# A change to a kernel

A Trainium2 kernel in raw Bass. Each change is traced through the code before it is run; then its result is given, and at the end why.

## The inputs

From the reference program:

~~~python
kernel_name = 'mk_hybrid_d1_jaxref_r4_0f58e4'
~~~

The reference program's inputs, by name, type and shape:

~~~text
L0_attn_a_x: float32 [32, 512, 256]
L0_attn_a_ln1_g: float32 [256]
L0_attn_a_ln1_b: float32 [256]
L0_attn_a_w_qkv: float32 [256, 768]
L0_attn_a_b_qkv: float32 [768]
L0_attn_a_w_out: float32 [256, 256]
L0_attn_a_b_out: float32 [256]
L0_attn_a_ln2_g: float32 [256]
L0_attn_a_ln2_b: float32 [256]
L0_attn_a_w1: float32 [256, 1024]
L0_attn_a_b1: float32 [1024]
L0_attn_a_w2: float32 [1024, 256]
L0_attn_a_b2: float32 [256]
L0_attn_b_Wq: float32 [256, 256]
L0_attn_b_bq: float32 [256]
L0_attn_b_Wk: float32 [256, 256]
L0_attn_b_bk: float32 [256]
L0_attn_b_Wv: float32 [256, 256]
L0_attn_b_bv: float32 [256]
L0_attn_b_Wo: float32 [256, 256]
L0_attn_b_bo: float32 [256]
L0_ffn_expert_embeddings: float32 [8, 256]
L0_ffn_first_linear: float32 [8, 512, 256]
L0_ffn_second_linear: float32 [8, 256, 512]
~~~

## The kernel

This version passes the check below. Parts that the changes do not touch are left out, as marked.

~~~python
from contextlib import ExitStack
import concourse.bass as bass
from concourse import mybir
F32 = mybir.dt.float32
F32R = mybir.dt.float32r
BF16 = mybir.dt.bfloat16
U32 = mybir.dt.uint32
ACT = mybir.ActivationFunctionType
ALU = mybir.AluOpType
AX = mybir.AxisListType
P = 128
NB, T, C = 32, 512, 256
TT = T // P
CT = C // P
NH, HD = 16, 16
NPAIR = NH // 2
# ... lines 17 to 19 left out
KPAD = BUCKET + T
NE, TOPK, EI = 8, 2, 512
# ... lines 22 to 30 left out
        for name, bank in jobs:
# ... lines 32 to 37 left out
        bank, k = self.of[job]
# ... lines 39 to 41 left out
class Chain:
    def __init__(self, sem, engine, per, passed):
        self.sem, self.engine, self.per, self.passed, self.n, self.i = sem, engine, per, passed, 0, 0
    def start(self, i):
        self.i, self.n = i, 0
    def link(self, ins):
        self.n += 1
        assert self.n <= self.per, "more links than per"
        ins.then_inc(self.sem, 1)
        self.engine.wait_ge(self.sem, self.i * self.per + self.n)
    def end(self):
        assert self.n == self.per, f"links: {self.n}, per: {self.per}"
def apart(engine, passed):
    engine.sem_inc(passed, 1)
# ... lines 56 to 68 left out
def stack(sp, QS, KS, kcol, parts, bounce, S, i):
# ... lines 70 to 75 left out
    for blk, (q, k) in enumerate((("q_hi", "k_hi"), ("q_hi", "k_lo"), ("q_lo", "k_hi"))):
        for e in range(2):
            to = 3 * HD * e + HD * blk
            by_head = {n: bounce[n[0]][n.endswith("lo") * 1].rearrange("(a e d) n -> e d a n", e=2, d=HD)[e] for n in (q, k)}
            sp.dma_start(QS[to:to + HD, e::2, :].bitcast(F32), by_head[q]).then_inc(S["stacked"], 16)
            sp.dma_start(KS[to:to + HD, :, kcol:kcol + T].bitcast(F32), by_head[k]).then_inc(S["stacked"], 16)
def statistics(nc, chain, src, st, mv, ready):
    for t in range(TT):
        ins = nc.vector.bn_stats(st[:, t, :], src[:, t, :])
    chain.link(ins)
    apart(chain.engine, chain.passed)
# ... lines 87 to 92 stand in the diff
    for t in range(TT):
        ins = engine.tensor_scalar(dst[:, t, :], src[:, t, :], mv[:, t, 0:1], rs[:, t:t + 1],
                                      ALU.subtract, ALU.mult)
    return ins
def transposes(nc, dst, src, c, ident):
    for t in range(TT):
        ins = nc.tensor.transpose(dst[:, t * P:(t + 1) * P], src[:, t, c * P:(c + 1) * P], ident[:])
# ... lines 100 to 105 left out
    b["idx"] = sb("idx", [P, TOPK * TT], U32)
    return b
TOP_LINKS, WEIGHT_LINKS, RANK_LINKS = 11, 5, 2 + 8 + 3
# ... lines 109 to 111 left out
def take_logits(nc, dve, b, J, bank, full, free, n):
    k = J.bank("logit")
    dve.wait_ge(full[k], J.turn(n, "logit"))
    nc.vector.tensor_copy(b["lg"][:], bank[k][:, 0:TT * NE].rearrange("p (t e) -> p t e", e=NE)).then_inc(free[k], 1)
    dve.wait_ge(free[k], J.drained(n, "logit"))
def route_top(nc, link, b, w, k):
    V = nc.vector
    src, eq, o, m, pm = (b["lg2"] if k else b["lg"]), b["eq"], b["o"], b["m"], b["pm"]
# ... lines 120 to 126 left out
def route_gap(nc, b, S):
    nc.vector.tensor_tensor(b["gap"][:], b["m"][:, 1, :], b["m"][:, 0, :], ALU.subtract).then_inc(S["gap_ready"], 1)
def route_weights(nc, dve, link, b, S, i):
    V = nc.vector
# ... lines 131 to 139 left out
def route_ranks(nc, dve, link, b, w, J, bank, full, free, n, S, i, tab, part=None):
    V = nc.vector
    o, p, rank, slot, r, s, kept, prod = (b[k] for k in ("o", "p", "rank", "slot", "r", "s", "kept", "prod"))
    cum = J.bank("cum")
    if part in (None, 0):
        dve.wait_ge(full[cum], J.turn(n, "cum"))
        link(V.tensor_tensor(rank[:], bank[cum][:, 0:TT * NE].rearrange("p (t e) -> p t e", e=NE),
                             b["carry"][:].unsqueeze(1).broadcast_to([P, TT, NE]), ALU.add))
        V.tensor_tensor(b["carry"][:], bank[cum][:, TT * NE:TT * NE + NE], b["carry"][:], ALU.add).then_inc(free[cum], 1)
        link(V.tensor_tensor(slot[:], rank[:], w["base"][:], ALU.add))
    for k in range(TOPK):
        if part in (None, k + 1):
            for what, dst in ((rank, r), (slot, s)):
                link(V.tensor_tensor(prod[:], o[:, k, :, :], what[:], ALU.mult))
                link(V.tensor_reduce(dst[:, k, :], prod[:], AX.X, ALU.add))
    if part in (None, 2):
        link(V.tensor_scalar(kept[:], r[:], 1.0, None, ALU.is_ge))
        link(V.scalar_tensor_tensor(kept[:], r[:], float(CAP), kept[:], ALU.is_le, ALU.mult))
        link(V.tensor_scalar(r[:], kept[:], -BIG, BIG, ALU.mult, ALU.add))
        V.tensor_tensor(tab["w"][:, bass.ds(i * TOPK * TT, TOPK * TT)].rearrange("p (k t) -> p k t", t=TT),
                        p[:], kept[:], ALU.mult)
        V.tensor_tensor(b["idx"][:].rearrange("p (k t) -> p k t", t=TT), s[:], r[:], ALU.add).then_inc(S["idx_ready"], 1)
# ... lines 162 to 168 left out
def count_picks(nc, pe, b, w, J, bank, full, free, S, i, turn=None):
    n = J.bank("cum")
    pe.wait_ge(free[n], J.turn(i if turn is None else turn, "cum"))
# ... lines 172 to 178 left out
def logits(nc, pe, zT, wr, J, bank, full, free, i, passed=None):
    n = J.bank("logit")
    pe.wait_ge(free[n], J.turn(i, "logit"))
# ... lines 182 to 192 left out
    nc.gpsimd.tensor_copy(tab["idx"][:, bass.ds(i * TOPK * TT, TOPK * TT)], b["idx"][:])
# ... lines 194 to 205 left out
        ins = nc.tensor.matmul(bank[n][0:width, 0:C], VT[:, c, lo:lo + width], wv[:, c, :], start=c == 0, stop=c == CT - 1)
    ins.then_inc(full[n], 1)
def project(nc, pe, XT, lo, w, m, J, bank, full, free, i):
    n = J.bank(("qk", m))
    pe.wait_ge(free[n], J.turn(i, ("qk", m)))
    for c in range(CT):
        ins = nc.tensor.matmul(bank[n][:], w[:, c, m * P:(m + 1) * P], XT[:, c, lo:lo + T], start=c == 0, stop=c == CT - 1)
    ins.then_inc(full[n], 1)
PARTS = (("q_hi", "q_lo", 0), ("q_hi", "q_lo", 1), ("k_hi", "k_lo", 0), ("k_hi", "k_lo", 1))
def high_parts(nc, act, parts, bqk, J, bank, full, S, i):
    for m, (hi, _, c) in enumerate(PARTS):
        n = J.bank(("qk", m))
        act.wait_ge(full[n], J.turn(i, ("qk", m)))
        nc.scalar.activation(parts[hi][:, c, :], bank[n][:], ACT.Identity, bias=bqk[:, m:m + 1]).then_inc(S["hi_ready"], 1)
def low_parts(nc, dve, parts, bqk, J, bank, free, S, i):
    for m, (hi, lo, c) in enumerate(PARTS):
        n = J.bank(("qk", m))
        dve.wait_ge(S["hi_ready"], 4 * i + m + 1)
# ... lines 224 to 252 left out
def semaphore(nc, used, name):
    used.append(nc.alloc_semaphore(name))
    return used[-1]
def banks(nc, ctx, used, prefix):
    return ([ctx.enter_context(nc.psum_tensor(f"{prefix}_bank{n}", [P, 512], F32)) for n in range(8)],
            [semaphore(nc, used, f"{prefix}_full{n}") for n in range(8)],
            [semaphore(nc, used, f"{prefix}_free{n}") for n in range(8)])
def sems(nc, used, prefix, names):
    return {n: semaphore(nc, used, f"{prefix}_{n}") for n in names.split()}
# ... lines 262 to 264 left out
def load_all(engine, sem, loads):
    for dst, src in loads:
        engine.dma_start(dst, src).then_inc(sem, 16)
# ... lines 268 to 283 left out
def after(engine, sem, value):
    if not isinstance(value, int) or value > 0:
        engine.wait_ge(sem, value)
def stack_half(sp, QS, KS, half, bounce, sem, kcol=0):
    by_head = {k: v.rearrange("s (f a e d) n -> s f e d a n", f=2, e=2, d=HD) for k, v in bounce.items()}
    for blk, (q, k) in enumerate(((0, 0), (0, 1), (1, 0))):
        for e in range(2):
            to = 3 * HD * e + HD * blk
            sp.dma_start(QS[to:to + HD, 8 * half + e:8 * half + 8:2, :].bitcast(F32), by_head["q"][q, half, e]).then_inc(sem, 16)
            sp.dma_start(KS[to:to + HD, 4 * half:4 * half + 4, kcol:kcol + T].bitcast(F32), by_head["k"][k, half, e]).then_inc(sem, 16)
HALF_DMAS = 12
NKT, QW = 5, 3 * BUCKET
def queries_of(kt):
    q0, q1 = max(0, P * kt - BUCKET), min(T, P * kt + 2 * BUCKET)
# ... lines 298 to 308 stand in the diff
    on_banks += [(("f1", m), 7) for m in range(FT)] + [(("f2", q), 5 + q) for q in range(2)]
    JM = Turns(on_banks)
    AT = {job: u for u, job, _ in MISC}
    JS = Turns([(("s", k), 2 + k % 2) for k in range(TT * NPAIR)])
    JA = Turns([(("st", u), u % 2) for u in range(STEPS)])
# ... lines 314 to 318 left out
    def sb(name, shape, dt=F32):
        return ctx.enter_context(nc.sbuf_tensor("l_" + name, shape, dt))
    bank, full, free = banks(nc, ctx, used, "l")
# ... lines 322 to 332 left out
    st = {k: sb("st" + k, [P, TT, 6]) for k in "FOC"}
    mv = {k: sb("mv" + k, [P, TT, 2]) for k in "FOC"}
# ... lines 335 to 337 left out
    hT = sb("hT", [P, CT, KPAD])
    parts = [sb(f"parts{n}", [P, 2, T], F32R) for n in range(2)]
    QS, KS = ([sb(f"{n}{p}", [P, heads, width], F32R) for p in range(2)] for n, heads, width in
              (("QS", NH, T), ("KS", NPAIR, KPAD)))
    VP = [sb(f"VP{p}", [P, NKT, NH, 2 * HD]) for p in range(2)]
    nm, mT = sb("nm", [P, TT, NH]), sb("mT", [NH // 2, T], F32R)
# ... lines 344 to 346 left out
    nT = sb("nT", [P, CT, T])
    y, res, z = sb("y", [P, TT, C]), sb("res", [P, TT, C]), sb("z", [P, TT, C])
    G = [parts[m // 2][:, m % 2, :].bitcast(F32) for m in range(4)]
# ... lines 350 to 356 stand in the diff
    bounce, bounced = d["bounce"], [S["bounced0"], S["bounced1"]]
    stacked, m_in = [S["stacked0"], S["stacked1"]], [S["m_in0"], S["m_in1"]]
    def mat(m):
# ... lines 360 to 371 left out
    CLEARED = 16 * (NE * CAP // T)
    block = ctx.enter_context(nc.Block())
    @block.sync
# ... lines 375 to 381 stand in the diff
        def row_of_maxima(f, buf, s):
            sp.dma_start(QS[buf][STACK:STACK + 1, 8 * f:8 * f + 8, :].bitcast(F32), mT[:, :].bitcast(F32)).then_inc(m_in[f], 16)
        def drained(n, job):
            sp.wait_ge(free[JM.bank(job)], JM.drained(n, job))
            apart(sp, S["sp_passed"])
        def bounce_part(n, m):
            drained(n, ("qk", m))
            sp.dma_start(bounce["qk"[m // 2]][:, (m % 2) * P:(m % 2 + 1) * P, :].rearrange("s p n -> p s n"),
                         parts[m % 2][:].bitcast(F32)).then_inc(bounced[m % 2], 16)
        def period(i, p, on_now):
            n = i + 2
            if "C" in on_now:
                for q in range(2):
                    drained(n - 1, ("f2", q))
                sp.dma_start(rows(d["x1"], i - 2), res[:]).then_inc(S["x1_out"], 16)
# ... lines 397 to 400 left out
            if "A" in on_now:
                drained(n, ("mT", 1))
                row_of_maxima(1, p, i)
            if "F" in on_now:
                sp.wait_ge(S["t0_ready"], i + 3)
                apart(sp, S["sp_passed"])
                sp.dma_start(rows(d["x2"], i + 2), x[:]).then_inc(S["t0_out"], 16)
            if "O" in on_now:
                if isinstance(i, int) and i == 1:
                    sp.wait_ge(S["cleared"], CLEARED)
# ... lines 411 to 417 left out
                sp.dma_start(res[:], rows(a["x"], i - 1)).then_inc(S["x_again"], 16)
            if "F" in on_now:
                if not isinstance(i, int) or i + 3 < NB:
                    sp.wait_ge(S["hh_ready"], i + 3)
# ... lines 422 to 424 left out
                    sp.dma_start(x[:], rows(a["x"], i + 3)).then_inc(S["x_in"], 16)
# ... lines 426 to 434 left out
                stack_half(sp, QS[p], KS[p], 0, bounce, stacked[0], BUCKET)
            if "S" in on_now:
                drained(n, ("mT", 0))
# ... lines 438 to 441 left out
        sp.wait_ge(S["cleared"], CLEARED)
        for k in range(2):
            sp.wait_ge(bounced[k], 32 * NB)
    @block.gpsimd
# ... lines 446 to 451 stand in the diff
        chain_f = Chain(S["poolF_own"], pool, 5, S["pool_passed"])
        chain_r = Chain(S["poolR_own"], pool, 1, S["pool_passed"])
        chain_o = Chain(S["poolO_own"], pool, 1, S["pool_passed"])
        chain_c = Chain(S["poolC_own"], pool, 1, S["pool_passed"])
        pool.wait_ge(S["weights"], LOADED)
        def everywhere(bias):
            return bias[:].unsqueeze(1).broadcast_to([P, TT, C])
        def period(i, p, on_now):
            if "C" in on_now:
                chain_c.start(i - 2)
                root(nc, pool, chain_c.link, mv["C"], rs["C"], rt["C"], half, S["statsC"], i - 1, S["rstdC"], S["pool_passed"])
            if "F" in on_now:
                chain_f.start(i + 2)
                pool.wait_ge(S["statsF"], i + 3)
# ... lines 466 to 473 left out
                V.tensor_tensor(r[:, 1, :], u[:, 1, :], half[:], ALU.pow).then_inc(S["rstdF"], 1)
# ... lines 475 to 477 left out
            if "O" in on_now:
# ... lines 479 to 484 left out
                V.tensor_tensor(res[:], res[:], y[:], ALU.add).then_inc(S["res_ready"], 1)
            if "C" in on_now:
                send_rows(nc, pool, z, b, d, S, i - 2, tab)
            if isinstance(i, int) and i == 1:
                pool.wait_ge(S["cleared"], CLEARED)
        periods(pool, period)
    @block.scalar
    def _(act):
        A = nc.scalar
        act.wait_ge(S["weights"], LOADED)
        act.wait_ge(S["consts"], 1)
        def copy(n, job, dst, height=P, func=ACT.Copy, **more):
            k = JM.bank(job)
            act.wait_ge(full[k], JM.turn(n, job))
            A.activation(dst, bank[k][0:height, :], func, **more).then_inc(free[k], 1)
        def period(i, p, on_now):
            n = i + 2
            for u in range(STEPS + FT + 1):
                slot, e = u // 2, u % 2
                if "A" in on_now and u < STEPS:
# ... lines 505 to 508 left out
                    act.wait_ge(full[e], JA.turn(i, ("st", u)))
# ... lines 510 to 517 left out
                for c in range(CT):
# ... lines 519 to 522 left out
                    if u == AT["zT", c] and "C" in on_now:
                        copy(n, ("zT", c), nT[:, c, :])
                    if u == AT["h2T", c] and "O" in on_now:
                        copy(n, ("h2T", c), nT[:, c, :], func=ACT.Identity, bias=b2[:, c:c + 1], scale=g2[:, c:c + 1])
                for m in range(4):
                    if u == AT["qk", m] and "F" in on_now:
                        k = JM.bank(("qk", m))
                        after(act, bounced[m % 2], 16 * (2 * (i + 2) + m // 2))
                        act.wait_ge(full[k], JM.turn(n, ("qk", m)))
                        A.activation(parts[m % 2][:, 0, :], bank[k][:], ACT.Identity, bias=bqk[:, m:m + 1]).then_inc(S["hi_ready"], 1)
                if u in (12, 21, 31, 41) and "A" in on_now:
                    g = u // 10 - 1
                    if g == 0:
# ... lines 536 to 542 stand in the diff
                    m = u - STEPS
                    if m < 2 and "F" in on_now:
                        act.wait_ge(bounced[m], 32 * (i + 3))
                    copy(n, ("f1", m), G[m % 4], func=ACT.Gelu, bias=bf1[:, m:m + 1])
        periods(act, period)
    @block.vector
    def _(dve):
        V = nc.vector
# ... lines 551 to 561 stand in the diff
        dve.wait_ge(S["zeroed"], 2)
        for p in range(2):
            V.memset(VP[p][:, :, :, HD:HD + 1], 1.0)
        dve.wait_ge(S["weights"], LOADED)
# ... lines 566 to 570 left out
        V.tensor_scalar(bqk[:, 0:CT], bqk[:, 0:CT], HD ** -0.5, None, ALU.mult).then_inc(S["consts"], 1)
        dve.wait_ge(S["consts"], 1)
        def add_bias(i, p, q):
# ... lines 574 to 576 left out
            tiles = [t for t in (2 * q, 2 * q + 1) if t < NKT]
# ... lines 578 to 582 left out
        def period(i, p, on_now):
            n = i + 2
            for u in range(STEPS + FT + 1):
                for k in max_jobs(u) if "S" in on_now else ():
                    if k == 0 and "A" in on_now:
                        dve.wait_ge(full[JM.bank(("mT", 0))], JM.turn(n - 1, ("mT", 0)))
                    if k == 16 and "A" in on_now:
                        dve.wait_ge(full[JM.bank(("mT", 1))], JM.turn(n, ("mT", 1)))
# ... lines 591 to 594 left out
                for q in range(3):
                    if u == AT["v", q] and "S" in on_now:
                        add_bias(i, 1 - p, q)
                if "F" in on_now:
                    if u == 1:
# ... lines 600 to 609 stand in the diff
                        for t in range(TT):
                            ins = V.tensor_scalar(hh[:, t, :], x[:, t, :], rs["F"][:, 1, t:t + 1], None, ALU.mult)
                        ins.then_inc(S["hh_ready"], 1)
                    for m in range(4):
                        if u == AT["qk", m]:
                            at = JM.bank(("qk", m))
                            dve.wait_ge(S["hi_ready"], 4 * (i + 2) + m + 1)
                            V.scalar_tensor_tensor(parts[m % 2][:, 1, :], bank[at][:], bqk[:, m:m + 1],
                                                   parts[m % 2][:, 0, :].bitcast(F32), ALU.add, ALU.subtract).then_inc(free[at], 1)
                if "O" in on_now:
# ... lines 620 to 639 left out
                    if u == 24:
                        dve.wait_ge(S["rstdO"], i)
                        normalize(nc, y, h2, mv["O"], rs["O"][:, 0, :]).then_inc(S["h2_ready"], 1)
                    if u == STEPS + FT:
                        dve.wait_ge(S["res_ready"], i)
                        for q in range(2):
                            at = JM.bank(("f2", q))
                            dve.wait_ge(full[at], JM.turn(n, ("f2", q)))
                            V.tensor_tensor(res[:, 2 * q:2 * q + 2, :], bank[at][:].rearrange("p (t n) -> p t n", t=2),
                                            res[:, 2 * q:2 * q + 2, :], ALU.add).then_inc(free[at], 1)
                            dve.wait_ge(free[at], JM.drained(n, ("f2", q)))
                if "C" in on_now:
# ... lines 652 to 658 stand in the diff
                        normalize(nc, res, z, mv["C"], rs["C"][:, 0, :]).then_inc(S["z_ready"], 1)
                    if u == AT["logit"]:
                        take_logits(nc, dve, b, JM, bank, full, free, n)
                    if u in (AT["logit"], AT["logit"] + 1):
                        route_top(nc, chain_c.link, b, w, u - AT["logit"])
                    if u == AT["logit"] + 2:
                        route_gap(nc, b, S)
                    if u == AT["logit"] + 4:
                        route_weights(nc, dve, chain_c.link, b, S, i - 2)
                    if AT["cum"] <= u < AT["cum"] + 3:
                        route_ranks(nc, dve, chain_c.link, b, w, JM, bank, full, free, n, S, i - 2, tab, u - AT["cum"])
            if isinstance(i, int) and i == 1:
                dve.wait_ge(S["cleared"], CLEARED)
        periods(dve, period)
    @block.tensor
    def _(pe):
        M = nc.tensor
        open_banks(pe, free)
        pe.wait_ge(S["weights"], LOADED)
        pe.wait_ge(S["consts"], 1)
# ... lines 679 to 682 left out
        def scores(i, p, u):
# ... lines 684 to 686 left out
            pe.wait_ge(free[e], JA.turn(i, ("st", u)))
# ... lines 688 to 693 left out
        def products(i, p, slot):
# ... lines 695 to 699 left out
            for e in range(2):
                pe.wait_ge(free[e], JA.drained(i, ("st", 2 * slot + e)))
# ... lines 702 to 725 left out
        def extra(i, p, job):
# ... lines 727 to 732 left out
            if kind == "logit":
                drained(n, ("zT", 0), ("zT", 1))
# ... lines 735 to 813 left out
def phase_experts(nc, ctx, used, a, d, prefix):
# ... lines 815 to 822 left out
    def sb(name, shape, dt=F32):
        return ctx.enter_context(nc.sbuf_tensor(prefix + name, shape, dt))
    bank, full, free = banks(nc, ctx, used, prefix)
# ... lines 826 to 832 left out
    S = sems(nc, used, prefix, "ident x_in0 x_in1 w_in w_hi w_lo x_hi h_hi y_out0 y_out1 sp_passed pe_passed")
    x_in, y_out = ([S[n + str(p)] for p in range(2)] for n in ("x_in", "y_out"))
# ... lines 835 to 915 left out
        V = nc.vector
# ... lines 917 to 941 left out
    def _(pe):
# ... lines 943 to 945 left out
        def transpose_rows(n, p, arrived):
            pe.wait_ge(x_in[p], arrived)
# ... lines 948 to 981 left out
def fetch_rows(nc, pool, got, idx, d, S, tab, i, p, link):
    link(nc.gpsimd.tensor_copy(idx[p][:], tab["idx"][:, bass.ds(i * TOPK * TT, TOPK * TT)]))
    apart(pool, S["pool_passed"])
    for n in range(TOPK * TT):
        pool.indirect_dma_start(got[p][:, n, :], None, d["done"], bass.IndirectOffsetOnAxis(ap=idx[p][:, n:n + 1], axis=0),
                                bounds_check=NE * CAP - 1, oob_is_err=False).then_inc(S[f"got{p}"], 16)
def combine(nc, link, x, got, wt, tab, i):
    link(nc.vector.tensor_copy(wt[:], tab["w"][:, bass.ds(i * TOPK * TT, TOPK * TT)]))
    for k in range(TOPK):
        for t in range(TT):
            n = k * TT + t
            ins = nc.vector.scalar_tensor_tensor(x[:, t, :], got[:, n, :], wt[:, n:n + 1], x[:, t, :], ALU.mult, ALU.add)
        if k == 0:
            link(ins)
# ... lines 996 to 1006 stand in the diff
    JA = Turns([(("st", n), n % 2) for n in range(2 * UNITS)])
    JO = Turns([(("o", g), 5) for g in range(NG)])
    def sb(name, shape, dt=F32):
        return ctx.enter_context(nc.sbuf_tensor("b_" + name, shape, dt))
    bank, full, free = banks(nc, ctx, used, "b")
# ... lines 1012 to 1019 left out
    got = [sb(f"got{p}", [P, TOPK * TT, C]) for p in range(2)]
    idx = [sb(f"idx{p}", [P, TOPK * TT], U32) for p in range(2)]
    wt, t0, tT = sb("wt", [P, TOPK * TT]), sb("t0", [P, TT, C]), sb("tT", [P, CT, T])
    st = {k: sb("st" + k, [P, TT, 6]) for k in "FO"}
    mv = {k: sb("mv" + k, [P, TT, 2]) for k in "FO"}
# ... lines 1025 to 1027 left out
    QS, KS = ([sb(f"{n}{p}", [P, heads, T], F32R) for p in range(2)] for n, heads in (("QS", NH), ("KS", NPAIR)))
    VP = [sb(f"VP{p}", [P, TT, NH, 2 * HD]) for p in range(2)]
    nm, mT = sb("nm", [P, TT, NH]), [sb(f"mT{f}", [NH // 2, T], F32R) for f in range(2)]
    pr, oT = sb("pr", [P, 2, HG, T]), sb("oT", [P, NG, T])
    sums, on, nT = sb("sums", [P, TT, NH]), sb("on", [P, TT, C]), sb("nT", [P, CT, T])
# ... lines 1033 to 1039 stand in the diff
    bounce, bounced = d["bounce"], [S["bounced0"], S["bounced1"]]
    stacked, m_in, got_in = [S["stacked0"], S["stacked1"]], [S["m_in0"], S["m_in1"]], [S["got0"], S["got1"]]
    def mat(m):
        return m.rearrange("(c p) n -> p c n", p=P)
# ... lines 1044 to 1053 left out
    def m_row(sp, f, buf, s):
        sp.dma_start(QS[buf][ROWS:ROWS + 1, 8 * f:8 * f + 8, :].bitcast(F32), mT[f][:, :].bitcast(F32)).then_inc(m_in[f], 16)
    @block.sync
    def _(sp):
        load_all(sp, S["weights"], loads)
        sp.dma_start(x[:], rows(d["x1"], 0)).then_inc(S["x_in"], 16)
        sp.wait_ge(S["casts"], 64)
        def period(i, p, on_now):
            n = i + 2
            if "O" in on_now:
# ... lines 1064 to 1067 left out
                sp.dma_start(res[:], rows(d["x2"], i - 1)).then_inc(S["res_in"], 16)
# ... lines 1069 to 1072 left out
            if "F" in on_now:
                sp.wait_ge(S["combined"], i + 3)
                apart(sp, S["sp_passed"])
                sp.dma_start(rows(d["x2"], i + 2), x[:]).then_inc(S["x2_out"], 16)
                if not isinstance(i, int) or i + 3 < NB:
                    sp.wait_ge(S["t0_ready"], i + 3)
# ... lines 1079 to 1081 left out
                    sp.dma_start(x[:], rows(d["x1"], i + 3)).then_inc(S["x_in"], 16)
            if "A" in on_now:
                sp.wait_ge(free[JM.bank(("mT", 1))], JM.drained(n, ("mT", 1)))
                apart(sp, S["sp_passed"])
                m_row(sp, 1, p, i)
            if "F" in on_now:
                after(sp, stacked[1], 16 * HALF_DMAS * (i + 2))
                apart(sp, S["sp_passed"])
                for m in range(4):
                    sp.wait_ge(free[JM.bank(("qk", m))], JM.drained(n, ("qk", m)))
# ... lines 1092 to 1100 left out
            if "S" in on_now:
                sp.wait_ge(free[JM.bank(("mT", 0))], JM.drained(n, ("mT", 0)))
                apart(sp, S["sp_passed"])
                m_row(sp, 0, 1 - p, i + 1)
            if "O" in on_now:
# ... lines 1106 to 1108 left out
                sp.dma_start(rows(d["x3"], i - 1), res[:]).then_inc(S["x3_out"], 16)
# ... lines 1110 to 1112 left out
        for k in range(2):
            sp.wait_ge(bounced[k], 32 * NB)
    @block.gpsimd
# ... lines 1116 to 1130 stand in the diff
                chain_f.start(i + 2)
                root(nc, pool, chain_f.link, mv["F"], rs["F"], rt["F"], half, S["statsF"], i + 3, S["rstdF"], S["pool_passed"])
                pool.wait_ge(S["rstdF"], i + 3)
                apart(pool, S["pool_passed"])
                normalize_on(V, x, t0, mv["F"], rs["F"][:, 0, :]).then_inc(S["t0_ready"], 1)
            if "C" in on_now:
                issue_rows(nc, pool, z, b, d, S, i - 2, tab)
            if "F" in on_now and (not isinstance(i, int) or i + 3 < NB):
                fetch.start(i + 3)
                fetch_rows(nc, pool, got, idx, d, S, tab, i + 3, 1 - p, fetch.link)
            if "O" in on_now:
                pool.wait_ge(S["res_in"], 16 * i)
                apart(pool, S["pool_passed"])
                V.tensor_tensor(res[:], res[:], bo[:].unsqueeze(1).broadcast_to([P, TT, C]), ALU.add).then_inc(S["res_ready"], 1)
            if "C" in on_now:
                pool.wait_ge(S["sent"], 16 * TOPK * TT * (i - 1))
            if "O" in on_now:
                chain_o.start(i - 1)
                root(nc, pool, chain_o.link, mv["O"], rs["O"], rt["O"], half, S["statsO"], i, S["rstdO"], S["pool_passed"])
                pool.wait_ge(S["rstdO"], i)
                apart(pool, S["pool_passed"])
                normalize_on(V, res, z, mv["O"], rs["O"][:, 0, :]).then_inc(S["z_ready"], 1)
        periods(pool, period)
    @block.scalar
    def _(act):
        A = nc.scalar
        act.wait_ge(S["weights"], LOADED)
        act.wait_ge(S["consts"], 1)
        def copy(n, job, dst, height=P):
            k = JM.bank(job)
            act.wait_ge(full[k], JM.turn(n, job))
            A.activation(dst, bank[k][0:height, :], ACT.Copy).then_inc(free[k], 1)
        def copy_group(s, g):
            act.wait_ge(S["pv_done"], TT * (NG * s + g + 1))
            A.activation(oT[:, g, :], outputs[:], ACT.Copy).then_inc(free[5], 1)
        def period(i, p, on_now):
            n = i + 2
            for u in range(UNITS):
                slot = u // 2
                if "A" in on_now:
                    if u % 2 == 0:
                        after(act, S["pv_done"], NG * TT * i + slot - 1)
                    for s in range(2):
                        k = JA.bank(("st", 2 * u + s))
                        act.wait_ge(full[k], JA.turn(i, ("st", 2 * u + s)))
                        A.activation(pr[:, slot % 2, 2 * (u % 2) + s, :], bank[k][:], ACT.Exp).then_inc(free[k], 1)
                if u == AT["mT", 1] and "A" in on_now:
                    after(act, m_in[1], 16 * i)
                    copy(n, ("mT", 1), mT[1][:, :], NH // 2)
                if u == 1 and "O" in on_now:
                    copy_group(i - 1, NG - 1)
                for c in range(CT):
                    if u == AT["tT", c] and "F" in on_now:
                        copy(n, ("tT", c), tT[:, c, :])
                    if u == AT["nT", c] and "O" in on_now:
# ... lines 1186 to 1193 stand in the diff
                    if u == AT["qk", m] and "F" in on_now:
                        after(act, bounced[m % 2], 16 * (2 * (i + 2) + m // 2))
                        act.wait_ge(full[JM.bank(("qk", m))], JM.turn(n, ("qk", m)))
                        A.activation(parts[m % 2][:, 0, :], bank[JM.bank(("qk", m))][:], ACT.Identity, bias=bqk[:, m:m + 1]).then_inc(S["hi_ready"], 1)
# ... lines 1198 to 1221 stand in the diff
        V.tensor_copy(w["tri"][:], trif)
# ... lines 1223 to 1230 stand in the diff
        def period(i, p, on_now):
            n = i + 2
            for u in range(UNITS):
                if "S" in on_now:
                    h = u // 2
                    if u == 0 and "A" in on_now:
                        dve.wait_ge(full[JM.bank(("mT", 0))], JM.turn(n - 1, ("mT", 0)))
                    if u == UNITS // 2 and "A" in on_now:
                        dve.wait_ge(full[JM.bank(("mT", 1))], JM.turn(n, ("mT", 1)))
# ... lines 1240 to 1242 left out
                        V.tensor_reduce(nm[:, t, h:h + 1], bank[k][:], AX.X, ALU.max, negate=True).then_inc(free[k], 1)
                if "F" in on_now:
                    if u == 0:
                        chain_f.start(i + 2)
# ... lines 1247 to 1258 stand in the diff
                            at = JM.bank(("qk", m))
                            V.scalar_tensor_tensor(parts[m % 2][:, 1, :], bank[at][:], bqk[:, m:m + 1], parts[m % 2][:, 0, :].bitcast(F32),
                                                   ALU.add, ALU.subtract).then_inc(free[at], 1)
                for q in range(2):
                    if u == AT["v", q] and "S" in on_now:
                        after(dve, S["pv_done"], NG * TT * i)
                        dve.wait_ge(full[JM.bank(("v", q))], JM.turn(n, ("v", q)))
                        at = JM.bank(("v", q))
                        V.tensor_tensor(VP[1 - p][:, 2 * q:2 * q + 2, :, 0:HD], bank[at][:].rearrange("p (t h d) -> p t h d", t=2, d=HD),
# ... lines 1268 to 1278 stand in the diff
                    for t in range(TT):
                        if u == AT["n", t]:
                            dve.wait_ge(full[JM.bank(("n", t))], JM.turn(n, ("n", t)))
# ... lines 1282 to 1287 left out
                    for q in range(2):
                        if u == AT["y", q]:
                            dve.wait_ge(S["res_ready"], i)
                            dve.wait_ge(full[JM.bank(("y", q))], JM.turn(n, ("y", q)))
                            at = JM.bank(("y", q))
# ... lines 1293 to 1306 stand in the diff
    def _(pe):
        M = nc.tensor
        open_banks(pe, free)
        pe.wait_ge(S["weights"], LOADED)
        pe.wait_ge(S["consts"], 1)
        def products(i, p, slot):
            g, kt = slot // TT, slot % TT
            if slot == NG * TT - 1:
                for n in (4 * slot + 2, 4 * slot + 3):
                    pe.wait_ge(free[JA.bank(("st", n))], JA.drained(i, ("st", n)))
# ... lines 1317 to 1326 left out
        def extra(i, p, job):
# ... lines 1328 to 1343 left out
            elif kind == "tT":
                pe.wait_ge(S["t0_ready"], i + 3)
                ins = transposes(nc, to, t0, k, ident)
            elif kind == "qk":
                if k == 0:
                    drained(n, ("tT", 0), ("tT", 1))
# ... lines 1350 to 1359 left out
            elif kind == "y":
                if k == 0:
                    drained(n, ("nT", 0), ("nT", 1))
                for t in (2 * k, 2 * k + 1):
                    for c in range(CT):
                        ins = M.matmul(to[:, (t % 2) * C:(t % 2 + 1) * C], nT[:, c, t * P:(t + 1) * P], wo[:, c, :],
                                       start=c == 0, stop=c == CT - 1)
            elif kind == "zT":
                pe.wait_ge(S["z_ready"], i)
                ins = transposes(nc, to, z, k, ident)
            else:
                drained(n, ("zT", 0), ("zT", 1))
                logits(nc, pe, nT, wr, JM, bank, full, free, n, S["pe_passed"])
            if kind not in ("cum", "logit"):
# ... lines 1374 to 1380 stand in the diff
                    if u % 16 == 0:
                        pe.wait_ge(m_in[u // 16], 16 * (i + 1))
                        if u == 16:
                            pe.wait_ge(stacked[1], 16 * HALF_DMAS * (i + 1))
                    for s in range(2):
                        k = JA.bank(("st", 2 * u + s))
                        pe.wait_ge(free[k], JA.turn(i, ("st", 2 * u + s)))
                        M.matmul(bank[k][:], KS[p][0:ROWS + 1, 2 * g + e, kt * P:(kt + 1) * P],
                                 QS[p][0:ROWS + 1, HG * g + 2 * e + s, :], start=True, stop=True).then_inc(full[k], 1)
                if u % 2 == 1:
                    if u > 1 and "A" in on_now:
                        products(i, p, u // 2 - 1)
                    if u == 1 and "O" in on_now:
                        products(i - 1, 1 - p, NG * TT - 1)
                if "S" in on_now:
                    h = u // 2
                    if u % 16 == 0:
                        pe.wait_ge(stacked[u // 16], 16 * HALF_DMAS * (i + 2))
                    for t in (2 * e, 2 * e + 1):
                        k = JS.bank(("s", 4 * h + t))
# ... lines 1401 to 1408 stand in the diff
                    if stage in on_now:
                        extra(i, p, job)
                    else:
# ... lines 1412 to 1414 left out
def phase_combine(nc, ctx, used, a, d, tab, out):
    def sb(name, shape, dt=F32):
        return ctx.enter_context(nc.sbuf_tensor("c_" + name, shape, dt))
    x = [sb(f"x{p}", [P, TT, C]) for p in range(2)]
    got = [sb(f"got{p}", [P, TOPK * TT, C]) for p in range(2)]
    idx = [sb(f"idx{p}", [P, TOPK * TT], U32) for p in range(2)]
    wt = sb("wt", [P, TOPK * TT])
    S = sems(nc, used, "c", "zeroed x_in0 x_in1 first got0 got1 sum_ready out0 out1 dve_own pool_own dve_passed pool_passed pe_passed sp_passed")
    x_in, left = [S["x_in0"], S["x_in1"]], [S["out0"], S["out1"]]
    block = ctx.enter_context(nc.Block())
    @block.sync
    def _(sp):
        for p in range(2):
            sp.dma_start(x[p][:], rows(d["x3"], p)).then_inc(x_in[p], 16)
        def sequence(i, j, p, last):
# ... lines 1430 to 1432 left out
            if not last:
                sp.wait_ge(left[p], 16 * j + 16)
                apart(sp, S["sp_passed"])
                sp.dma_start(x[p][:], rows(d["x3"], i + 2)).then_inc(x_in[p], 16)
# ... lines 1437 to 1444 left out
    def _(pool):
        pool.wait_ge(S["zeroed"], 1)
        chain = Chain(S["pool_own"], pool, 1, S["pool_passed"])
        first = S["first"]
        fetch_rows(nc, pool, got, idx, d, S, tab, 0, 0, lambda ins: (ins.then_inc(first, 1), pool.wait_ge(first, 1)))
# ... lines 1450 to 1462 left out
    def _(dve):
        for p in range(2):
            ins = nc.vector.memset(got[p][:], 0.0)
        ins.then_inc(S["zeroed"], 1)
        chain = Chain(S["dve_own"], dve, 2, S["dve_passed"])
        dve.wait_ge(S["zeroed"], 1)
        def sequence(i, j, p):
            chain.start(i)
            dve.wait_ge(x_in[p], 16 * j + 16)
            dve.wait_ge(S[f"got{p}"], 16 * TOPK * TT * (j + 1))
            combine(nc, chain.link, x[p], got[p], wt, tab, i).then_inc(S["sum_ready"], 1)
# ... lines 1474 to 1478 left out
def program(nc, a, out):
    d = {n: nc.dram_tensor(f"d_{n}", (NB * T, C), F32).ap() for n in ("x1", "x2", "x3", "queue", "done")}
    d["bounce"] = {n: nc.dram_tensor(f"d_{n}_parts", (2, C, T), F32).ap() for n in "qk"}
    with ExitStack() as ctx:
        tab = {"idx": ctx.enter_context(nc.sbuf_tensor("tab_idx", [P, NB * TOPK * TT], U32)),
               "w": ctx.enter_context(nc.sbuf_tensor("tab_w", [P, NB * TOPK * TT], F32))}
        for phase, *more in ((phase_local, tab), (phase_experts, "e1_"), (phase_alibi, tab), (phase_experts, "e2_"),
                             (phase_combine, tab, out)):
            with ExitStack() as own:
                used = []
                phase(nc, own, used, a, d, *more)
            nc.clear_and_free_semaphores(used)
# ... lines 1491 to 1557 left out
~~~

## The check

Each version is built for the chip and then run in the instruction-level simulator with its race detector on. The run must end, and the outputs must be finite and agree with the reference within bounds. A version can fail by a data race, a semaphore race, a deadlock, NaN or inf, wrong values, a read of memory that it has not written, or a refusal by the build. The simulator fills memory that was never written with NaN and refuses most reads of bytes that still belong to an earlier tile. The race detector takes semaphore waits and drains, with what follows from them, as order. Queue order serves between TensorE's matmuls and transposes, except in the row-tile case below; on another engine it does not order a compute instruction's write after an earlier compute instruction's read, whatever the distance. It also counts as data races, when nothing orders them, two engines on one PSUM bank and 32-partition quadrant, reads included; two matmuls from different row tiles of one tiling mode into one bank and quadrant; and two Pool instructions in which different Q7 cores both read or both write the same 16 partitions, the cores being counted from each operand's start partition. A wait on an engine's compute instruction covers its earlier compute instructions. Most reads of SBUF or PSUM bytes last written under another tensor's name are refused, padding included.

## Change 1, to the kernel above

~~~diff
--- before.py
+++ after.py
@@ -87,6 +87,15 @@
     for t in range(TT):
         ins = nc.vector.bn_aggr(mv[:, t, :], st[:, t, :])
     ins.then_inc(ready, 1)
+def some_statistics(nc, chain, src, st, mv, ready, f):
+    for t in (2 * f, 2 * f + 1):
+        ins = nc.vector.bn_stats(st[:, t, :], src[:, t, :])
+    chain.link(ins)
+    apart(chain.engine, chain.passed)
+    for t in (2 * f, 2 * f + 1):
+        ins = nc.vector.bn_aggr(mv[:, t, :], st[:, t, :])
+    if f == 1:
+        ins.then_inc(ready, 1)
 def normalize(nc, src, dst, mv, rs):
     return normalize_on(nc.vector, src, dst, mv, rs)
 def normalize_on(engine, src, dst, mv, rs):
@@ -298,11 +307,11 @@
     return q0, q1, q0 - (P * kt - BUCKET)
 def phase_local(nc, ctx, used, a, d, tab):
     STEPS = 2 * NG * NKT
-    MISC = [(0, ("v", 0), "S"), (1, ("mT", 1), "A"), (2, ("v", 1), "S"), (3, ("v", 2), "S"), (5, ("zT", 0), "C"),
-            (6, ("zT", 1), "C"), (7, ("hT", 0), "F"), (8, ("hT", 1), "F"), (9, ("n", 0), "O"), (10, ("n", 1), "O"),
-            (11, ("n", 2), "O"), (12, ("n", 3), "O"), (13, "logit", "C"), (14, ("nT", 0), "O"), (15, ("nT", 1), "O"),
-            (16, ("qk", 0), "F"), (17, ("y", 0), "O"), (18, ("qk", 1), "F"), (19, ("y", 1), "O"), (20, "cum", "C"),
-            (21, ("qk", 2), "F"), (24, ("qk", 3), "F"), (28, ("h2T", 0), "O"), (30, ("h2T", 1), "O"), (38, ("mT", 0), "S")]
+    MISC = [(0, ("v", 0), "S"), (1, ("mT", 1), "A"), (2, ("v", 1), "S"), (3, ("v", 2), "S"), (6, ("zT", 0), "C"),
+            (7, ("zT", 1), "C"), (8, ("hT", 0), "F"), (9, ("hT", 1), "F"), (10, ("n", 0), "O"), (11, ("n", 1), "O"),
+            (12, ("n", 2), "O"), (12, ("n", 3), "O"), (14, "logit", "C"), (15, ("nT", 0), "O"), (16, ("nT", 1), "O"),
+            (17, ("qk", 0), "F"), (18, ("y", 0), "O"), (19, ("qk", 1), "F"), (20, ("y", 1), "O"), (21, "cum", "C"),
+            (22, ("qk", 2), "F"), (24, ("qk", 3), "F"), (29, ("h2T", 0), "O"), (31, ("h2T", 1), "O"), (38, ("mT", 0), "S")]
     on_banks = [(job, (7, 5, 6)[n % 3]) for n, (_, job, _) in enumerate(MISC)]
     MISC += [(STEPS + m, ("f1", m), "O") for m in range(FT)]
     MISC += [(STEPS + 1, ("f2", q), "O") for q in range(2)]
@@ -350,7 +359,7 @@
     b = route_tiles(sb)
     zero = z
     masks, trif = y[:, 0:2, 0:QW], y[:, 2, 0:P]
-    S = sems(nc, used, "l", """weights zeroed cleared consts casts x_in statsF statsO statsC rstdF rstdO rstdC t0_ready hh_ready
+    S = sems(nc, used, "l", """weights zeroed zero_ready cleared consts casts x_in statsF statsO statsC rstdF rstdO rstdC t0_ready hh_ready
         hi_ready bounced0 bounced1 stacked0 stacked1 m_in0 m_in1 pv_done sums_own t0_out y_in yb_ready h2_ready x_again
         res_ready x1_out z_ready gap_ready gap_exp picks_ready idx_ready sent f_own o_own c_own poolF_own poolR_own
         poolO_own poolC_own dve_passed pool_passed pe_passed sp_passed act_passed""")
@@ -375,7 +384,7 @@
     def _(sp):
         sp.dma_start(x[:], rows(a["x"], 0)).then_inc(S["x_in"], 16)
         load_all(sp, S["weights"], loads)
-        sp.wait_ge(S["zeroed"], 1)
+        sp.wait_ge(S["zero_ready"], 1)
         for t in range(NE * CAP // T):
             sp.dma_start(queue[t], zero[:]).then_inc(S["cleared"], 16)
         sp.wait_ge(S["casts"], 32)
@@ -446,6 +455,9 @@
     def _(pool):
         V = nc.gpsimd
         V.memset(half[:], -0.5)
+        V.memset(QS[1][:].bitcast(F32), 0.0)
+        V.memset(KS[1][:].bitcast(F32), 0.0)
+        V.memset(VP[1][:], 0.0).then_inc(S["zeroed"], 1)
         pool.wait_ge(S["zeroed"], 2)
         for p in range(2):
             pool.dma_start(KS[p][STACK:STACK + 1, :, :], a["c_one"]).then_inc(S["casts"], 16)
@@ -536,7 +548,7 @@
                         act.wait_ge(full[JM.bank(("n", 3))], JM.turn(n, ("n", 3)))
                     act.wait_ge(S["pv_done"], NKT * (NG * i + g + 1))
                     A.activation(oT[:, g, :], outputs[:], ACT.Copy).then_inc(free[4], 1)
-                if u == 16 and "C" in on_now:
+                if u == 17 and "C" in on_now:
                     act.wait_ge(S["gap_ready"], i - 1)
                     A.activation(b["e2"][:], b["gap"][:], ACT.Exp).then_inc(S["gap_exp"], 1)
                 if STEPS <= u < STEPS + FT and "O" in on_now:
@@ -551,11 +563,10 @@
         chain_f = Chain(S["f_own"], dve, 1, S["dve_passed"])
         chain_o = Chain(S["o_own"], dve, 1, S["dve_passed"])
         chain_c = Chain(S["c_own"], dve, 1 + ROUTER_LINKS, S["dve_passed"])
-        V.memset(zero[:], 0.0).then_inc(S["zeroed"], 1)
-        for p in range(2):
-            V.memset(QS[p][:].bitcast(F32), 0.0)
-            V.memset(KS[p][:].bitcast(F32), 0.0)
-            V.memset(VP[p][:], 0.0)
+        V.memset(zero[:], 0.0).then_inc(S["zero_ready"], 1)
+        V.memset(QS[0][:].bitcast(F32), 0.0)
+        V.memset(KS[0][:].bitcast(F32), 0.0)
+        V.memset(VP[0][:], 0.0)
         V.memset(hT[:, :, 0:BUCKET], 0.0)
         V.memset(b["carry"][:], 0.0)
         V.memset(w["ones"][:], 1.0).then_inc(S["zeroed"], 1)
@@ -600,10 +611,10 @@
                         chain_f.start(i + 2)
                         dve.wait_ge(S["x_in"], 16 * (i + 3))
                         statistics(nc, chain_f, x, st["F"], mv["F"], S["statsF"])
-                    if u == 4:
+                    if u == 5:
                         dve.wait_ge(S["rstdF"], i + 3)
                         normalize(nc, x, x, mv["F"], rs["F"][:, 0, :]).then_inc(S["t0_ready"], 1)
-                    if u == 5:
+                    if u == 6:
                         dve.wait_ge(S["t0_ready"], i + 3)
                         for c in range(CT):
                             after(dve, full[JM.bank(("h2T", c))], JM.turn(n - 1, ("h2T", c)))
@@ -652,7 +663,7 @@
                     if u == 0:
                         chain_c.start(i - 2)
                         statistics(nc, chain_c, res, st["C"], mv["C"], S["statsC"])
-                    if u == 3:
+                    if u == 4:
                         dve.wait_ge(S["rstdC"], i - 1)
                         if not isinstance(i, int) or i > 2:
                             dve.wait_ge(S["sent"], 16 * TOPK * TT * (i - 2))
@@ -996,11 +1007,11 @@
     return ins
 def phase_alibi(nc, ctx, used, a, d, tab):
     ROWS = STACK + 6
-    MISC = [(2, ("v", 0), "S"), (3, ("v", 1), "S"), (4, "cum", "C"), (5, ("n", 0), "O"), (6, ("n", 1), "O"), (7, ("tT", 0), "F"),
-            (8, ("n", 2), "O"), (9, ("tT", 1), "F"), (10, ("n", 3), "O"), (11, ("mT", 1), "A"), (12, ("qk", 0), "F"),
-            (13, ("nT", 0), "O"), (14, ("qk", 1), "F"), (15, ("nT", 1), "O"), (16, ("qk", 2), "F"), (17, ("y", 0), "O"),
-            (18, ("qk", 3), "F"), (19, ("y", 1), "O"), (20, ("mT", 0), "S"), (26, ("zT", 0), "O"), (27, ("zT", 1), "O"),
-            (29, "logit", "O")]
+    MISC = [(2, ("v", 0), "S"), (3, ("v", 1), "S"), (5, ("n", 0), "O"), (6, "cum", "C"), (6, ("n", 1), "O"), (7, ("n", 2), "O"),
+            (8, ("n", 3), "O"), (9, ("mT", 1), "A"), (10, ("tT", 0), "F"), (11, ("tT", 1), "F"), (12, ("nT", 0), "O"),
+            (13, ("nT", 1), "O"), (14, ("qk", 0), "F"), (15, ("y", 0), "O"), (16, ("qk", 1), "F"), (17, ("y", 1), "O"),
+            (18, ("qk", 2), "F"), (20, ("mT", 0), "S"), (22, ("qk", 3), "F"), (26, ("zT", 0), "O"), (27, ("zT", 1), "O"),
+            (30, "logit", "O")]
     AT = {job: u for u, job, _ in MISC}
     JM = Turns([(job, 6 + n % 2) for n, (_, job, _) in enumerate(MISC)])
     JS = Turns([(("s", n), 2 + n % 3) for n in range(2 * UNITS)])
@@ -1033,7 +1044,7 @@
     res, z = sb("res", [P, TT, C]), sb("z", [P, TT, C])
     b = route_tiles(sb)
     trif = z[:, 0, 0:P]
-    S = sems(nc, used, "b", """weights zeroed casts consts x_in got0 got1 combined statsF statsO rstdF rstdO t0_ready hi_ready
+    S = sems(nc, used, "b", """weights zeroed got_zeroed casts consts x_in got0 got1 combined statsF statsO rstdF rstdO t0_ready hi_ready
         bounced0 bounced1 stacked0 stacked1 m_in0 m_in1 pv_done sums_own on_ready x2_out res_in res_ready x3_out z_ready
         gap_ready gap_exp picks_ready idx_ready sent fetch_own f_own o_own c_own poolF_own poolO_own
         dve_passed pool_passed pe_passed sp_passed act_passed""")
@@ -1116,15 +1127,19 @@
     def _(pool):
         V = nc.gpsimd
         V.memset(half[:], -0.5)
-        pool.wait_ge(S["zeroed"], 1)
+        fetch = Chain(S["fetch_own"], pool, 1, S["pool_passed"])
+        fetch.start(0)
+        pool.wait_ge(S["got_zeroed"], 2)
+        fetch_rows(nc, pool, got, idx, d, S, tab, 0, 0, fetch.link)
+        V.memset(QS[1][:].bitcast(F32), 0.0)
+        V.memset(KS[1][:].bitcast(F32), 0.0)
+        V.memset(VP[1][:], 0.0).then_inc(S["zeroed"], 1)
+        pool.wait_ge(S["zeroed"], 2)
         for p in range(2):
             pool.dma_start(KS[p][STACK:ROWS + 1, :, :], a["c_alibi_k"]).then_inc(S["casts"], 16)
             pool.dma_start(QS[p][STACK:ROWS, :, :], a["c_alibi_q"]).then_inc(S["casts"], 16)
-        fetch = Chain(S["fetch_own"], pool, 1, S["pool_passed"])
         chain_f = Chain(S["poolF_own"], pool, 1, S["pool_passed"])
         chain_o = Chain(S["poolO_own"], pool, 1, S["pool_passed"])
-        fetch.start(0)
-        fetch_rows(nc, pool, got, idx, d, S, tab, 0, 0, fetch.link)
         pool.wait_ge(S["weights"], LOADED)
         def period(i, p, on_now):
             if "F" in on_now:
@@ -1186,8 +1201,8 @@
                         copy(n, ("nT", c), nT[:, c, :])
                     if u == AT["zT", c] and "O" in on_now:
                         copy(n, ("zT", c), nT[:, c, :])
-                if u in (10, 17, 25) and "A" in on_now:
-                    if u == 10:
+                if u in (9, 17, 25) and "A" in on_now:
+                    if u == 9:
                         after(act, full[JM.bank(("n", 3))], JM.turn(n, ("n", 3)))
                     copy_group(i, u // 8 - 1)
                 for m in range(4):
@@ -1198,24 +1213,24 @@
                 if u == AT["mT", 0] and "S" in on_now:
                     after(act, m_in[0], 16 * (i + 1))
                     copy(n, ("mT", 0), mT[0][:, :], NH // 2)
-                if u == 0 and "C" in on_now:
+                if u == 2 and "C" in on_now:
                     act.wait_ge(S["gap_ready"], i - 1)
                     A.activation(b["e2"][:], b["gap"][:], ACT.Exp).then_inc(S["gap_exp"], 1)
         periods(act, period)
     @block.vector
     def _(dve):
         V = nc.vector
-        chain_f = Chain(S["f_own"], dve, 3, S["dve_passed"])
-        chain_o = Chain(S["o_own"], dve, 1 + TOP_LINKS, S["dve_passed"])
+        chain_f = Chain(S["f_own"], dve, 6, S["dve_passed"])
+        chain_o = Chain(S["o_own"], dve, 2 + TOP_LINKS, S["dve_passed"])
         chain_c = Chain(S["c_own"], dve, WEIGHT_LINKS + RANK_LINKS, S["dve_passed"])
         for p in range(2):
-            V.memset(QS[p][:].bitcast(F32), 0.0)
-            V.memset(KS[p][:].bitcast(F32), 0.0)
-            V.memset(got[p][:], 0.0)
-            V.memset(VP[p][:], 0.0)
+            V.memset(got[p][:], 0.0).then_inc(S["got_zeroed"], 1)
+        V.memset(QS[0][:].bitcast(F32), 0.0)
+        V.memset(KS[0][:].bitcast(F32), 0.0)
+        V.memset(VP[0][:], 0.0)
         V.memset(b["carry"][:], 0.0)
         V.memset(w["ones"][:], 1.0).then_inc(S["zeroed"], 1)
-        dve.wait_ge(S["zeroed"], 1)
+        dve.wait_ge(S["zeroed"], 2)
         for p in range(2):
             V.memset(VP[p][:, :, :, HD:HD + 1], 1.0)
         dve.wait_ge(S["weights"], LOADED)
@@ -1223,8 +1238,8 @@
         V.tensor_scalar(wqk[:, :, 0:C], wqk[:, :, 0:C], HD ** -0.5, None, ALU.mult)
         V.tensor_scalar(bqk[:, 0:CT], bqk[:, 0:CT], HD ** -0.5, None, ALU.mult).then_inc(S["consts"], 1)
         dve.wait_ge(S["consts"], 1)
-        def add_pick(f, k, buf):
-            for t in range(TT):
+        def add_pick(k, buf, tiles):
+            for t in tiles:
                 ins = V.scalar_tensor_tensor(x[:, t, :], got[buf][:, k * TT + t, :], wt[:, k * TT + t:k * TT + t + 1], x[:, t, :],
                                              ALU.mult, ALU.add)
             return ins
@@ -1247,12 +1262,15 @@
                         dve.wait_ge(S["x_in"], 16 * (i + 3))
                         dve.wait_ge(got_in[p], 8 * TOPK * TT * (i - p + 4))
                         chain_f.link(V.tensor_copy(wt[:], tab["w"][:, bass.ds((i + 2) * TOPK * TT, TOPK * TT)]))
-                        chain_f.link(add_pick(i + 2, 0, p))
-                    if u == 1:
-                        add_pick(i + 2, 1, p).then_inc(S["combined"], 1)
-                        dve.wait_ge(S["combined"], i + 3)
-                    if u == 3:
-                        statistics(nc, chain_f, x, st["F"], mv["F"], S["statsF"])
+                    if u < 4:
+                        ins = add_pick(u // 2, p, (u % 2 * 2, u % 2 * 2 + 1))
+                        if u < 3:
+                            chain_f.link(ins)
+                        else:
+                            ins.then_inc(S["combined"], 1)
+                            dve.wait_ge(S["combined"], i + 3)
+                    if u in (4, 5):
+                        some_statistics(nc, chain_f, x, st["F"], mv["F"], S["statsF"], u - 4)
                     for m in range(4):
                         if u == AT["qk", m]:
                             dve.wait_ge(S["hi_ready"], 4 * (i + 2) + m + 1)
@@ -1268,11 +1286,13 @@
                                         bv[:].rearrange("p (h d) -> p h d", d=HD).unsqueeze(1).broadcast_to([P, 2, NH, HD]),
                                         ALU.add).then_inc(free[at], 1)
                 if "C" in on_now:
-                    if u == 2:
+                    if u == 0:
+                        route_gap(nc, b, S)
+                    if u == 3:
                         chain_c.start(i - 2)
                         route_weights(nc, dve, chain_c.link, b, S, i - 2)
-                    if u in (5, 6, 7):
-                        route_ranks(nc, dve, chain_c.link, b, w, JM, bank, full, free, n, S, i - 2, tab, u - 5)
+                    if u in (6, 7, 8):
+                        route_ranks(nc, dve, chain_c.link, b, w, JM, bank, full, free, n, S, i - 2, tab, u - 6)
                 if "O" in on_now:
                     if u == 0:
                         chain_o.start(i - 1)
@@ -1293,14 +1313,13 @@
                             V.tensor_tensor(res[:, 2 * q:2 * q + 2, :], bank[at][:].rearrange("p (t n) -> p t n", t=2),
                                             res[:, 2 * q:2 * q + 2, :], ALU.add).then_inc(free[at], 1)
                             dve.wait_ge(free[JM.bank(("y", q))], JM.drained(n, ("y", q)))
-                    if u == 20:
-                        statistics(nc, chain_o, res, st["O"], mv["O"], S["statsO"])
+                    if u in (AT["y", 1] + 1, AT["y", 1] + 2):
+                        some_statistics(nc, chain_o, res, st["O"], mv["O"], S["statsO"], u - AT["y", 1] - 1)
                     if u == AT["logit"]:
                         take_logits(nc, dve, b, JM, bank, full, free, n)
                         route_top(nc, chain_o.link, b, w, 0)
                     if u == AT["logit"] + 1:
                         route_top(nc, chain_o.link, b, w, 1)
-                    if u == AT["logit"] + 2:
                         route_gap(nc, b, S)
         periods(dve, period)
     @block.tensor
@@ -1374,7 +1393,6 @@
                 ins.then_inc(full[JM.bank(job)], 1)
         def period(i, p, on_now):
             n = i + 2
-            todo = {u: (job, stage) for u, job, stage in MISC}
             for u in range(UNITS):
                 g, kt, e = u // 8, u % 8 // 2, u % 2
                 if "A" in on_now:
@@ -1401,8 +1419,7 @@
                         pe.wait_ge(free[k], JS.turn(i + 1, ("s", 4 * h + t)))
                         M.matmul(bank[k][:], QS[1 - p][0:ROWS, h, t * P:(t + 1) * P], KS[1 - p][0:ROWS, h // 2, :],
                                  start=True, stop=True).then_inc(full[k], 1)
-                if u in todo:
-                    job, stage = todo[u]
+                for job, stage in ((job, stage) for at, job, stage in MISC if at == u):
                     if stage not in on_now or job not in ("cum", "logit"):
                         pe.wait_ge(free[JM.bank(job)], JM.turn(n, job))
                         apart(pe, S["pe_passed"])
~~~

### Trace

1. The hunks in order.
 - `some_statistics`: new helper, bn_stats/bn_aggr on two tiles per call, one link per call, `ready` on f == 1.
 - Local MISC: most jobs one step later, same list order; n2 and n3 both at 12.
 - Local `zero_ready` replaces `zeroed` for SP's clearing DMAs.
 - Local Pool zeroes QS[1], KS[1], VP[1] and incs `zeroed`; DVE keeps index 0.
 - Local ACT Exp of the gap moves from 16 to 17; DVE normalize F 4 to 5, hh 5 to 6, normalize C 3 to 4.
 - Alibi MISC reordered, so banks 6/7 are reassigned; logit at 30, cum and n1 both at 6.
 - Alibi `got_zeroed`; Pool takes its first fetch early and zeroes QS[1], KS[1], VP[1].
 - Alibi ACT copy_group at 9; Exp of the gap moves from u 0 to u 2.
 - Alibi chains: f 6, o 2 + TOP_LINKS; `add_pick` split over u 0..3; statistics split over 4, 5 and over y1+1, y1+2.
 - Alibi C: `route_gap` added at u 0, weights at 3, ranks at 6..8.
 - Alibi O: the line `if u == AT["logit"] + 2:` removed, its body `route_gap(nc, b, S)` kept.
 - Alibi PE: the `todo` dict becomes a loop over MISC.

2. Local zeroing. Does any waiter of `zeroed` now pass early? Pool's VP[1] memset incs by 1, DVE's `w["ones"]` memset by 1; Pool and DVE both wait for 2. DVE then writes `VP[p][:, :, :, HD:HD + 1]` for both p after seeing Pool's increment, which covers the QS[1] and KS[1] memsets. SP waits `zero_ready` 1, whose only increment follows the memset of `zero`. Each wait has its full count.

3. Local MISC. The list order is kept, so `(7, 5, 6)[n % 3]` gives each job its old bank. n2 and n3 share step 12; ACT at u == 12 waits `full[JM.bank(("n", 3))]`, so n3 could not move to 13. Does PE issue both? The local PE loop is left out. The printed list already carries f1 m=1 and both f2 jobs on STEPS + 1, so sharing a step is not new, but how the unseen loop handles it cannot be read here. Logit at 14 gives route_top at 14, 15, `route_gap` at 16, ACT Exp at 17, weights at 18: in order, with one gap increment per period.

4. Alibi start. Fetch 0 writes got[0] after `pool.wait_ge(S["got_zeroed"], 2)`, and DVE incs once per got memset, so both buffers are zeroed first. Pool and DVE again wait `zeroed` 2 before the casts and before the ones column. No gap here.

5. Chains. chain_f: wt, then picks at u 0, 1, 2, then statistics at 4 and 5 make 6; per is 6. The pick at u 3 incs `combined` and is waited. `chain_o`: two statistics links plus TOP_LINKS; y1 is at 17, so they fall at 18 and 19, then the logit at 30, 31. The picks at u 0/1 are k = 0 on tiles 0,1 and 2,3; u 2/3 are k = 1 on the same: each x tile gets both addends, with links between. Sound.

6. Alibi PE step 6 holds cum and n1. The new loop issues both in list order, cum first; DVE at 6 does `route_ranks` under C before n1 under O. Indices 3 and 4 lie on banks 7 and 6. copy_group at u 9 waits for n3 at 8; PE has issued it by then. No cycle appears in these.

7. Router gap in alibi. After the edit the O block reads `if u == AT["logit"] + 1:` / `route_top(..., 1)` / `route_gap(nc, b, S)`, both at u 31, since the removed `if` left its body at the same indentation. The C block also gained `if u == 0: route_gap(nc, b, S)`. So `b["gap"]` is written and `gap_ready` incremented twice per block. By hand: in period 1, O on block 0, u 31: gap_ready 1. In period 2, C on block 0, u 0: gap_ready 2; u 31: 3. In period 3, u 0: 4. In the middle, at period 17, u 0 makes it 32.

8. ACT's side: at u 2 under C, `act.wait_ge(S["gap_ready"], i - 1)`, then the Exp reads `b["gap"]`. In period 2 it waits for 1, which is met by period 1's u 31. The u 0 write of period 2 (increment 2) is not covered. At period 17 it waits for 16, met about half the run earlier. So the semaphore no longer orders the read against the u 0 write. The second write stores the same difference, since `m` is unchanged until the next route_top, so values alone would not suffer.

9. Does another path order DVE's u 0 write before ACT's u 2 Exp? ACT at u 2 waits for `full` of st jobs 4 and 5, issued by PE in the A part of u 2. Before that, PE's S part of u 1 writes s jobs 2 and 3 on banks 4 and 2; job 3 waits for bank 2 freed by the reduce of job 0, which DVE does at u 0. In DVE's u 0 code the S reduces come ahead of the C block, so that increment precedes `route_gap`. Job 5 would need job 2's reduce at DVE u 1, after the gap, yet PE issues it in the S part of u 2, after st jobs 4 and 5. `copy_group` at u 1 waits `pv_done`, from `products` in PE's u 1 ahead of its S part. First extra job: v0 at PE u 2, also later. ACT therefore never learns of the u 0 gap write before its Exp.

10. Does the reverse order hold? At DVE u 0 the waits, its own chain's apart, are on x_in, got_in, mT and s banks, none posted after this period's Exp; `route_weights` and its use of the Exp come at u 3. So the write and the read are unordered in both directions. The u 31 write is ordered, since the u 0 reduce follows it on DVE and reaches ACT as in step 9. The PSUM page's rule that increments fire on the producing instruction's completion does not help, because the covering value is not awaited before this period's Exp.

11. Weighing. Nothing in local printed lines fails, with the caveat on its unseen PE loop for step 12. In alibi the doubled `route_gap` leaves DVE's write of `gap` at u 0 unordered with ACT's read at u 2 from period 2 on, on every schedule. All gap_ready increments come from one engine in order, so a data race is the likelier label than a semaphore race; a hang is not expected, since surplus increments only loosen waits. The forecast is a data race on the SBUF tile `gap`.

Verdict before the run: it fails with a data race (chance of passing: 6 in 100).

### Result

The version failed with a data race.

~~~text
RaceCondition: Single-core race (core 0)
WRITE(b_gap) without proper synchronization with prior op READ(b_gap) which is Activation instruction #2560, but this WRITE is only synchronized with Activation instructions through #2552.
Prior Instruction I-16285 : ACT Activation wait:S[b_gap_ready]>=R[Activation_tmp_16267] out=[dt.float32@b_e2_set:[[4, 128], [1, 4]]] in=[dt.float32@b_gap_set:[[4, 128], [1, 4]], 0, 1, 0] func=ActivationFunctionType.Exp  update:S[b_gap_exp]++1
Current Instruction I-18317 : DVE TensorTensor wait:S[b_f_own]>=R[DVE_tmp_18314] out=[dt.float32@b_gap_set:[[4, 128], [1, 4]]] in=[dt.float32@b_m_set+4:[[8, 128], [1, 4]], dt.float32@b_m_set:[[8, 128], [1, 4]]] op=AluOpType.subtract  update:S[b_gap_ready]++1
~~~

## Trying a fix

Steps 7 to 10 found this: DVE I-18317 is the u 0 `route_gap`, ACT I-16285 (#2560) the Exp whose wait surplus `gap_ready` counts satisfy; order reaches only #2552. One increment per block is needed; u 31's call goes, since the moved Exp suits u 0.

~~~diff
--- before.py
+++ after.py
@@ -1321,5 +1321,4 @@
                     if u == AT["logit"] + 1:
                         route_top(nc, chain_o.link, b, w, 1)
-                        route_gap(nc, b, S)
         periods(dve, period)
     @block.tensor
~~~

Count i - 1 of `gap_ready` now comes exactly from the u 0 subtraction of period i, so the Exp at u 2 follows it. DVE's u 0 waits need nothing that ACT does after that Exp, so no cycle appears. The next gap write follows `route_weights`, which likely waits for `gap_exp` in left-out lines. The main risk is a second fault hidden behind this one, in the reordered jobs. Chance of passing: 86 in 100.

The patched version passed the check.

The pass bears out the pairing of the u 0 write with the Exp, and that one increment per block suffices. It does not test the hunks one by one, and the patched version was not run on a chip. The patch cures the fault and gives up nothing of the change's reordering: gap at u 0, Exp at u 2. The forecast's order through `gap_exp` rests on left-out lines. `phase_local` shows one `route_gap` per block and needs no mending.

## Why change 1 failed

The check's rule decides: only semaphore waits and drains order two engines. Before the change one call at u 31 (logit 29, plus 2) gave one increment per block, which the next period's Exp awaited.

On a chip the u 0 call appears to rewrite the same difference. But with "S" off nothing printed holds period 33's Exp, whose wait for 32 is met in period 17, behind period 32's u 31 write: it can read an older gap.

The trace in hindsight. Steps 7 to 9 decided the case and their finding holds.

Step 8 is false in "met about half the run earlier". After period k's u 0 the count is 2(k-1), so 16 is reached in period 9, eight periods before 17, under a quarter of the run. The finding does not depend on it. Step 8's "values alone would not suffer" and step 10's "The u 31 write is ordered" are false for the last periods: both need the s banks, which are idle once "S" is off.

Step 9 takes the reduce's position from lines partly left out; the message agrees with it. Step 3's doubt about the unseen local PE loop is settled: the patched version keeps n2 and n3 both at 12 and passes. No second fault showed.

To carry over. When a producer that increments a counting semaphore is moved, count its increments per period after the edit, and check that the old call is gone. A surplus increment can let the consumer's wait pass before the newest write, unless something else orders that write.
